# A change to a kernel

A Trainium2 kernel in raw Bass. Each change is traced through the code before it is run; then its result is given, and at the end why.

## The inputs

From the reference program:

~~~python
kernel_name = 'mk_gnn_resnorm_d2_gnn_r32_5ad580'
~~~

The reference program's inputs, by name, type and shape:

~~~text
x: float32 [3125, 64]
src: int32 [100000]
dst: int32 [100000]
edge_attr_16: float32 [100000, 16]
edge_type_4: int32 [100000]
L0_gnn_W1e: float32 [144, 64]
L0_gnn_b1e: float32 [64]
L0_gnn_W2e: float32 [64, 64]
L0_gnn_b2e: float32 [64]
L0_gnn_W1n: float32 [128, 64]
L0_gnn_b1n: float32 [64]
L0_gnn_W2n: float32 [64, 64]
L0_gnn_b2n: float32 [64]
L1_gnn_W0: float32 [4, 64, 64]
L1_gnn_root0: float32 [64, 64]
L1_gnn_b0: float32 [64]
L1_gnn_W1: float32 [4, 64, 64]
L1_gnn_root1: float32 [64, 64]
L1_gnn_b1: float32 [64]
L1_gnn_W2: float32 [4, 64, 64]
L1_gnn_root2: float32 [64, 64]
L1_gnn_b2: float32 [64]
~~~

## The kernel

This version passes the check below. Parts that the changes do not touch are left out, as marked.

~~~python
from contextlib import ExitStack
import concourse.bass as bass
from concourse import mybir
ALU = mybir.AluOpType
ACT = mybir.ActivationFunctionType
X_AXIS = mybir.AxisListType.X
F32 = mybir.dt.float32
BF16 = mybir.dt.bfloat16
I32 = mybir.dt.int32
U32 = mybir.dt.uint32
I16 = mybir.dt.int16
P = 128
HID = 64
EPS = 1e-5
GT = 8
REC = HID + 4
SRCLOC, PLACE, TYPE, PT = HID, HID + 1, HID + 2, HID + 3
PER_BANK = 512 // REC
SPAN = 2
K3 = 3 * HID
ROWW = 2 * K3
def gnn_kernel(nc, x, src, dst, edge_attr, edge_type, W1e, b1e, W2e, b2e, W1n, b1n, W2n, b2n,
               rel_w, rel_root, rel_b, out):
    N = x.shape[0]
    E, ED = edge_attr.shape
    R = rel_w[0].shape[0]
    NB = -(-N // P)
    NP = NB * P
    LAST = N - (NB - 1) * P
    EP = 125
    EC = E // EP
    EG = EC // GT
    NS = -(-NB // SPAN)
    KEYS = NB * NS
    NG = -(-((E + KEYS * (P - 1)) // P + NB * (GT - 1)) // GT)
    NG += -NG % 4
    NT = NG * GT
    QUADS = NG // 4
    TP = NT // P
    GP = NG // 2
    BANKS = -(-NB // PER_BANK)
    CH = -(-NB // 4)
# ... lines 43 to 48 stand in the diff
    ends_d = nc.dram_tensor("ends_d", [1, KEYS], F32, kind="Internal").ap()
    rows_d = nc.dram_tensor("rows_d", [2, NT, P], BF16, kind="Internal").ap()
    recs_by_group = recs.rearrange("(g p j) w -> p g (j w)", p=P, j=GT)
# ... lines 52 to 54 left out
    with ExitStack() as ctx:
# ... lines 56 to 59 left out
        def sem(name):
            return ctx.enter_context(nc.semaphore(name))
        ident = sb("ident", [P, P])
        ident_b = sb("ident_b", [P, P], BF16)
        ones = sb("ones", [P, P])
        before = sb("before", [P, P])
        not_before = sb("not_before", [P, P])
        iota_i = sb("iota_i", [P, 512], I32)
        iota_f = sb("iota_f", [P, P])
# ... lines 69 to 80 left out
        we8 = sb("we8", [P, GT, HID])
# ... lines 82 to 105 left out
        goff = sb("goff", [1, NG * 3], I32)
        WORDS = 27200
        arena = sb("arena", [P, WORDS])
        def carve(at, words, dt=F32, parts=P):
            assert at + words <= WORDS
            ap = arena[0:parts, at:at + words]
            return (ap if dt == F32 else ap.bitcast(dt)), at + words
        at = 0
        hist, at = carve(at, EC * NS, parts=NB)
        hist_v = hist.rearrange("k (e s) -> k e s", s=NS)
        meta, at = carve(at, 4 * EC, parts=EP)
        meta = meta.rearrange("p (e w) -> p e w", w=4)
        src_i, at = carve(at, EC, I32, EP)
        dst_i, at = carve(at, EC, I32, EP)
        type_i, at = carve(at, EC, I32, EP)
        part_i, at = carve(at, EC, I32, EP)
        block_b, at = carve(at, EC // 2, BF16, EP)
        span_b, at = carve(at, EC // 2, BF16, EP)
        ones_e, at = carve(at, EC // 2, BF16, EP)
# ... lines 125 to 130 left out
        b_hot, at = carve(at, GT * NB // 2, BF16, EP)
        b_hot = b_hot.rearrange("p (e k) -> p e k", k=NB)
        s_hot = []
        for s in range(2):
            t, at = carve(at, GT * NS // 2, BF16, EP)
# ... lines 136 to 147 stand in the diff
        addr_out, rec_out, ea, ea_t = [], [], [], []
        for s in range(2):
# ... lines 150 to 157 left out
        no_edge, at = carve(at, GT * REC)
        no_edge = no_edge.rearrange("p (j w) -> p j w", w=REC)
        ends_b, at = carve(at, KEYS)
        ends_scratch, at = carve(at, KEYS)
        row_ends = ends_b.rearrange("p (k s) -> p k s", s=NS)[:, 0:NB - 1, NS - 1]
        passed, at = carve(at, TP * (NB - 1))
        passed = passed.rearrange("p (j k) -> p j k", k=NB - 1)
        gpassed, at = carve(at, 2 * (NB - 1))
        gpassed = gpassed.rearrange("p (j k) -> p j k", k=NB - 1)
        at = 0
        row_in, rec_in, ohT, oh, z, msg = [], [], [], [], [], []
# ... lines 169 to 181 left out
        for s in range(2):
            t, at = carve(at, GT * HID)
            z.append(t.rearrange("p (j f) -> p j f", f=HID))
# ... lines 185 to 190 stand in the diff
        mean_n = mean_n.rearrange("p (b w) -> p b w", b=NB)
        rows_sb, at = carve(at, TP * P, BF16)
        rows_sb = rows_sb.rearrange("q (m c p) -> q m c p", m=2, p=P)
        at = loops_at
        oh4, gb, part_sum, agg_t = [], [], [], []
# ... lines 196 to 207 stand in the diff
            agg_t.append(t.rearrange("p (b m n) -> p b m n", b=4, m=2))
        tiles_i = sb("tiles_i", [NB, NS], I32)
        tiles_f = sb("tiles_f", [NB, NS])
# ... lines 211 to 214 left out
        first = sb("first", [NB, NS])
# ... lines 216 to 221 left out
        sums = ps("sums", [P, BANKS * 512])
        sums_v = sums[:].rearrange("p (a b) -> p a b", a=BANKS)
        gat = ps("gat", [P, 2048])
        work = [gat[:, 512 * k:512 * k + 512] for k in range(4)]
        accp = [sums[:, 1024 * s:1024 * s + 1024] for s in range(2)]
        hot_turned = gat[:, 0:512].bitcast(BF16)
        same = gat[:, 512:1536]
        found = gat[:, 1536:2048]
        ea_turned_ps = sums[:, 0:512]
        term_ps = [sums[:, 512 + 512 * s:1024 + 512 * s] for s in range(2)]
# ... lines 232 to 245 left out
        recs_blank = sem("recs_blank")
# ... lines 247 to 259 left out
        hots_t_out = sem("hots_t_out")
        same_mm = sem("same_mm")
# ... lines 262 to 267 stand in the diff
        term_e_mm = sem("term_e_mm")
        rec_made = sem("rec_made")
# ... lines 270 to 272 left out
        meta_kept = sem("meta_kept")
# ... lines 274 to 306 left out
        rec_loaded = [sem(f"rec_loaded{s}") for s in range(4)]
        rows_loaded = [sem(f"rows_loaded{s}") for s in range(4)]
# ... lines 309 to 320 stand in the diff
            return n + 1 + PRE
        def group_loop(eng, body):
            body(0, 0)
            with eng.Fori(0, QUADS - 1) as i:
                for u in range(1, 5):
                    body(4 * i + u, u)
            for g in range(NG - 3, NG):
                body(g, g % 4)
# ... lines 329 to 343 left out
        def _(sp):
            for t, a in ((dst_i, dst), (src_i, src), (type_i, edge_type)):
                sp.dma_start(t, a.rearrange("(p e) -> p e", p=EP)).then_inc(edges_in, 16)
            sp.wait_ge(zeroed, 1)
            sp.dma_start(xn[:, 0:NB - 1, :],
                         x[0:(NB - 1) * P, :].rearrange("(b p) f -> p b f", p=P)).then_inc(x_in, 16)
            sp.dma_start(xn[0:LAST, NB - 1, :], x[(NB - 1) * P:N, :]).then_inc(x_in, 16)
            attr = edge_attr.rearrange("(p e) f -> p (e f)", p=EP)
            def load_attr(g, s):
                sp.wait_ge(ea_turned, done(g - 2))
# ... lines 354 to 359 stand in the diff
            sp.dma_start(ends_b, ends_d.to_broadcast([P, KEYS])).then_inc(ends_in, 16)
            with sp.Fori(1, EG // 2) as i:
                for s in range(2):
                    load_attr(2 * i + s, s)
            sp.wait_ge(tables_made, 2)
            sp.dma_start(offsets[0:1, :], off_i[:]).then_inc(tables_in, 16)
            sp.dma_start(goff[0:1, :], goff_i[0:GP, :, :].rearrange("g j w -> g (j w)")).then_inc(tables_in, 16)
            for s in range(2):
                sp.wait_ge(rec_stored[s], 16 * GT * (EG // 2))
            with sp.Fori(0, QUADS) as i:
                for u in range(4):
                    sp.wait_ge(meta_kept, done(4 * i + u - 4))
# ... lines 372 to 374 left out
            sp.wait_ge(rows_cast, TP // 2)
# ... lines 376 to 378 left out
            sp.wait_ge(meta_kept, done(NG - 1))
            sp.wait_ge(rows_stored, 32)
            for l in range(2 * LAYERS):
                with sp.Fori(0, QUADS) as i:
                    for u in range(4):
                        n = l * NG + 4 * i + u
                        sp.wait_ge(ohT_made, done(n - 4))
                        m = 2 if l < LAYERS else 1
                        sp.dma_start(row_in[u][:, 0:m, :],
                                     rows_by_group[0:m, bass.ds(4 * i + u, 1), :].rearrange("m a e -> a m e")
                                     .to_broadcast([P, m, GT * P])).then_inc(rows_loaded[u], 16)
# ... lines 390 to 395 stand in the diff
            sp.wait_ge(normed, 2)
            sp.dma_start(out[0:(NB - 1) * P, :].rearrange("(b p) f -> p b f", p=P),
                         hn[:, 0:NB - 1, :]).then_inc(stored, 16)
            sp.dma_start(out[(NB - 1) * P:N, :], hn[0:LAST, NB - 1, :]).then_inc(stored, 16)
            sp.wait_ge(stored, 32)
        @block.gpsimd
        def _(pool):
            pool.memset(ident[:], 0.0).then_inc(pool_step, 1)
            pool.memset(ones[:], 1.0).then_inc(pool_step, 1)
# ... lines 405 to 415 left out
            pool.wait_ge(recs_blank, 16)
# ... lines 417 to 424 left out
            pool.wait_ge(meta_kept, done(NG - 1))
            for l in range(LAYERS):
                with pool.Fori(0, QUADS) as i:
                    for u in range(4):
                        n = l * NG + 4 * i + u
# ... lines 430 to 436 stand in the diff
            pool.wait_ge(tables_in, 32)
            for k in range(LAYERS):
# ... lines 439 to 442 left out
                pool.memset(acc, 0.0).then_inc(acc_zeroed, 1)
                pool.wait_ge(acc_zeroed, k + 1)
                with pool.Fori(0, QUADS) as i:
                    for u in range(4):
                        m = k * NG + 4 * i + u
                        reg = pool.alloc_register(f"acc_at{k}_{u}")
                        pool.load([reg], goff[0:1, bass.ds(3 * (4 * i + u) + 2, 1)])
# ... lines 450 to 463 stand in the diff
            act.dma_start(w_ab[:, HID:2 * HID], W1e[HID:2 * HID, :]).then_inc(weights_in, 16)
            act.dma_start(b1e_all[:], b1e.partition_broadcast(P)).then_inc(weights_in, 16)
# ... lines 466 to 471 left out
            for c in range(CHUNKS):
                act.wait_ge(hist_mm, c + 1)
                act.copy(hist[:, HC * NS * c:HC * NS * (c + 1)], work[c % 4][0:NB, 0:HC * NS]).then_inc(hist_out, 1)
# ... lines 475 to 481 left out
            def turn_state(t):
                for c in range(CH):
                    w = P * len(chunk(c))
                    act.wait_ge(turn_mm, CH * t + c + 1)
                    act.copy(cat[0:HID, 512 * c:512 * c + w], work[c % 2][0:HID, 0:w]).then_inc(turn_out, 1)
            def split_terms(l):
                for c in range(CH + 1):
# ... lines 489 to 494 left out
                    if c > 0:
                        n = len(chunk(c - 1))
# ... lines 497 to 509 stand in the diff
                rank_copies(s, s)
            with act.Fori(1, EG // 2) as i:
# ... lines 512 to 515 left out
            with act.Fori(0, QUADS) as i:
                for u in range(4):
                    act.wait_ge(meta_loaded[u], 16 * i + 16)
                    act.copy(meta_t[:, bass.ds(GT * (4 * i + u), GT), :], rec_in[u][:, :, HID:REC]
                             ).then_inc(meta_kept, 1)
# ... lines 521 to 524 left out
            for l in range(2 * LAYERS):
                if 0 < l < LAYERS:
                    split_terms(l)
                if l >= LAYERS:
                    k = l - LAYERS
                    if k == 0:
                        act.wait_ge(var_ready, 1)
# ... lines 532 to 551 stand in the diff
                        act.wait_ge(mean_turned, CH * l + c + 1)
                        act.copy(mean_t[:, 512 * c:512 * c + w], work[c % 2][0:HID + 1, 0:w]).then_inc(mean_t_out, 1)
                    for c in range(CH):
                        w = P * len(chunk(c))
                        act.wait_ge(agg_mm, CH * l + c + 1)
                        act.copy(cat[HID:P, 512 * c:512 * c + w], work[2 + c % 2][HID:P, 0:w]).then_inc(agg_out, 1)
                    for c in range(CH):
                        w = P * len(chunk(c))
                        act.wait_ge(hidden_mm, CH * l + c + 1)
                        act.activation(hidden[:, 512 * c:512 * c + w], work[c % 2][0:HID, 0:w], ACT.Silu,
                                       bias=b1n_c[:, 0:1]).then_inc(hidden_out, 1)
# ... lines 563 to 572 left out
            act.activation(stat[:, 2, :], stat[:, 1, :], ACT.Sqrt, bias=eps[:, 0:1],
                           scale=1.0 / HID).then_inc(sd_ready, 1)
        @block.tensor
        def _(pe):
# ... lines 577 to 588 left out
            def turn_hots(g):
                pe.wait_ge(hots_made, g + 1)
                for j in range(GT):
                    ins = pe.transpose(hot_turned[0:NB, j * P:j * P + EP], b_hot[:, j, :], ident_b[0:EP, 0:EP])
                ins.then_inc(hots_turned, 1)
            pe.wait_ge(hist_out, CHUNKS)
            turn_hots(0)
            pe.wait_ge(rows_counted, 1)
            pe.matmul(small_ps[0:NB, 0:1], before[0:NB, 0:NB], row_tiles[:], start=True, stop=True
# ... lines 598 to 652 stand in the diff
                        pe.wait_ge(turn_out, CH * t + c - 1)
                    for m, b in enumerate(chunk(c)):
                        ins = pe.transpose(work[c % 2][0:HID, m * P:(m + 1) * P], state[:, b, :], ident[:])
# ... lines 656 to 665 left out
            pe.wait_ge(rec_made, EG)
# ... lines 667 to 670 left out
            pe.wait_ge(meta_kept, done(NG - 1))
# ... lines 672 to 681 left out
            def load_off(tab, first_at, count, top):
                names[0] += 1
                regs = [pe.alloc_register(f"off{names[0]}_{j}") for j in range(count)]
                pe.load(regs, tab[0:1, bass.ds(first_at, count)])
                return regs, [pe.snap(r, min_val=0, max_val=t) for r, t in zip(regs, top)]
            for l in range(2 * LAYERS):
# ... lines 688 to 694 left out
                else:
                    k = l - LAYERS
                    if k == 0:
                        pe.wait_ge(rel_in, 16 * 6 * LAYERS)
                        pe.wait_ge(state_ready, CH * LAYERS)
# ... lines 700 to 708 left out
                        pe.wait_ge(layer_out, k)
# ... lines 710 to 716 stand in the diff
                    if l < LAYERS:
# ... lines 718 to 726 stand in the diff
                        ins = pe.matmul(at, ohT[s][:, 1, j * P:(j + 1) * P], table_next[:, bass.ds(off[j], K3)],
                                        start=False, stop=l >= LAYERS)
                        if l < LAYERS:
                            ins = pe.matmul(at, ohT[s][:, 2, j * P:(j + 1) * P],
# ... lines 731 to 768 stand in the diff
                        if c >= 2:
# ... lines 770 to 820 left out
        def _(dve):
            steps = [0]
            def step(ins):
                steps[0] += 1
                ins.then_inc(dve_step, 1)
                dve.wait_ge(dve_step, steps[0])
# ... lines 827 to 846 left out
            dve.tensor_copy(ident_b[:], ident[:]).then_inc(consts_cast, 1)
# ... lines 848 to 862 left out
            def rank_hots(g, s):
                cols = bass.ds(GT * g, GT)
                dve.tensor_tensor(b_hot, block_b[:, cols].unsqueeze(2).to_broadcast([EP, GT, NB]),
                                  iota_b[0:EP, 0:NB].unsqueeze(1).to_broadcast([EP, GT, NB]), ALU.is_equal)
# ... lines 867 to 872 stand in the diff
            step(dve.tensor_scalar(part_i, dst_i, P - 1, None, ALU.bitwise_and))
            dve.tensor_copy(meta[:, :, PLACE - HID], part_i)
# ... lines 875 to 890 left out
            dve.wait_ge(row_start_mm, 1)
# ... lines 892 to 899 stand in the diff
                dve.tensor_tensor(behind[:, :, 0:EP],
                                  same[0:EP, :].rearrange("p (j e) -> p j e", e=P)[:, :, 0:EP],
                                  not_before[0:EP, 0:EP].unsqueeze(1).to_broadcast([EP, GT, EP]),
# ... lines 903 to 915 stand in the diff
                                                 in1=bits_i, op0=ALU.bitwise_and, op1=ALU.bitwise_or))
                kept(6, dve.tensor_scalar(slot_i, slot_i, 7, GT - 1, ALU.logical_shift_right, ALU.bitwise_and))
                if loaded is not None:
                    dve.wait_ge(rec_stored[s], loaded)
                dve.tensor_tensor(addr_out[s], bits_i, slot_i, ALU.bitwise_or).then_inc(rank_step, 1)
                dve.tensor_copy(rec_out[s][:, :, HID:REC], meta[:, bass.ds(GT * g, GT), :])
                dve.wait_ge(term_e_mm, g + 1)
                dve.wait_ge(rank_step, STEPS * g + STEPS)
                dve.tensor_tensor(rec_out[s][:, :, 0:HID],
                                  term_ps[s][0:EP, :].rearrange("p (j f) -> p j f", j=GT),
                                  b1e_all[0:EP, :].unsqueeze(1).to_broadcast([EP, GT, HID]),
                                  ALU.add).then_inc(rec_made, 1)
# ... lines 928 to 948 left out
            dve.tensor_scalar(goff_i[:, :, 2], gblk_f[:], float(R * HID), None, ALU.mult).then_inc(tables_made, 1)
            with dve.Fori(1, EG // 2 - 1) as i:
                for s in range(2):
                    rank(2 * i + s, s, 16 * GT * i)
# ... lines 953 to 959 stand in the diff
                    if c < CH:
                        n = len(chunk(c))
                        dve.wait_ge(split_high, CH * l + c + 1)
                        dve.tensor_tensor(rest[:, 4 * c:4 * c + n, :, :],
                                          work[c % 4][:, 0:P * n].rearrange("p (b m f) -> p b m f", b=n, m=2),
                                          table[:, 4 * c:4 * c + n, :, 0, :], ALU.subtract).then_inc(split_rest, 1)
# ... lines 966 to 990 left out
            for l in range(2 * LAYERS):
                if 0 < l < LAYERS:
                    split_terms(l)
                if l >= LAYERS:
                    k = l - LAYERS
                    if k == 0:
                        for c in range(ROOTS):
                            n = min(8, NB - 8 * c)
                            dve.wait_ge(back_mm, c + 1)
                            dve.tensor_tensor(v[:, 8 * c:8 * c + n, :],
                                              work[c % 2][:, 0:n * HID].rearrange("p (b f) -> p b f", b=n),
                                              xn[:, 8 * c:8 * c + n, :], ALU.add).then_inc(back_out, 1)
# ... lines 1003 to 1005 left out
                        dve.wait_ge(rel_in, 16 * 6 * LAYERS)
# ... lines 1007 to 1009 left out
                def transposed_hots(g, u, i, l=l):
                    n = l * NG + g
                    s = u % 2
                    dve.wait_ge(rows_loaded[u % 4], nth_use(l, i, u) if not isinstance(g, int)
                                else 16 * (QUADS * l + g // 4 + 1))
                    dve.wait_ge(gathered, done(2 * (n - 2) + 1))
# ... lines 1016 to 1022 left out
                    ins.then_inc(ohT_made, 1)
                def messages(g, u, i, l=l):
                    n = l * NG + g
# ... lines 1026 to 1045 stand in the diff
                    dve.wait_ge(summed, done(n - 2))
                    for j in range(GT):
# ... lines 1048 to 1062 stand in the diff
                        transposed_hots(g + 1, u + 1, i)
                    if l < LAYERS:
# ... lines 1065 to 1072 stand in the diff
                    dve.wait_ge(summed, done(l * NG + NG - 1))
                    if l == 0:
# ... lines 1075 to 1085 left out
                    for c in range(BANKS):
                        bs = bank_blocks(c)
                        ins = dve.tensor_tensor(mean_n[:, bs[0]:bs[-1] + 1, 0:HID], bank_view(sums_v, c, 0, HID),
# ... lines 1089 to 1091 left out
                    for c in range(CH):
                        w = P * len(chunk(c))
                        dve.wait_ge(delta_mm, CH * l + c + 1)
                        at = cat[0:HID, 512 * c:512 * c + w]
# ... lines 1096 to 1102 stand in the diff
                        at = acc[:, R * HID * b:R * HID * e].rearrange("p (b r f) -> p b r f", r=R, f=HID)
                        dve.tensor_tensor(at, at, inv_cnt[:, b:e, :].unsqueeze(3).to_broadcast([P, e - b, R, HID]),
                                          ALU.mult).then_inc(agg_ready, 1)
                    to = v[:] if k == LAYERS - 1 else hn
# ... lines 1107 to 1121 left out
def kernel(**inputs):
# ... lines 1123 to 1128 left out
    for name in _INS:
        a = _np.ascontiguousarray(inputs[name])
        arrays[f"in_{name}_dram"] = a
        args.append(nc.dram_tensor(f"in_{name}_dram", a.shape, _mybir.dt.from_np(a.dtype), kind="ExternalInput").ap())
# ... lines 1133 to 1136 left out
~~~

## The check

Each version is built for the chip and then run in the instruction-level simulator with its race detector on. The run must end, and the outputs must be finite and agree with the reference within bounds. A version can fail by a data race, a semaphore race, a deadlock, NaN or inf, wrong values, a read of memory that it has not written, or a refusal by the build. The simulator fills memory that was never written with NaN and refuses most reads of bytes that still belong to an earlier tile.

## Change 1, to the kernel above

~~~diff
--- before.py
+++ after.py
@@ -43,6 +43,7 @@
     ROOTS = -(-NB // 8)
     LAYERS = 3
     HC = 32
+    POOL_HOTS = GT // 2
     CHUNKS = EC // HC
     assert EP * EC == E and EG % 2 == 0 and GT * ED == P and R == 4 and NT % P == 0 and GP <= P and EC % HC == 0
     recs = nc.dram_tensor("recs", [NT * P, REC], F32, kind="Internal").ap()
@@ -136,12 +137,16 @@
             s_hot.append(t.rearrange("p (e k) -> p e k", k=NS))
         bt_b, at = carve(at, GT * P // 2, BF16, NB)
         bt_b = bt_b.rearrange("k (j e) -> k j e", e=P)
-        bt_f, at = carve(at, GT * P, F32, NB)
-        bt_f = bt_f.rearrange("k (j e) -> k j e", e=P)
+        count_f, at = carve(at, GT * NS, F32, NB)
+        count_f = count_f.rearrange("k (j s) -> k j s", s=NS)
+        count_b = []
+        for s in range(2):
+            t, at = carve(at, GT * 3 * NS // 2, BF16, NB)
+            count_b.append(t.rearrange("k (j m s) -> k j m s", m=3, s=NS))
         behind, at = carve(at, GT * P // 2, BF16, EP)
         behind = behind.rearrange("p (j e) -> p j e", e=P)
-        picked, at = carve(at, GT * NS, F32, EP)
-        picked = picked.rearrange("p (j k) -> p j k", k=NS)
+        picked, at = carve(at, GT * 3 * NS, F32, EP)
+        picked = picked.rearrange("p (j m k) -> p j m k", m=3, k=NS)
         slot_f, at = carve(at, GT, F32, EP)
         slot_i, at = carve(at, GT, I32, EP)
         bits_i, at = carve(at, GT, I32, EP)
@@ -185,6 +190,8 @@
         for s in range(2):
             t, at = carve(at, GT * REC)
             msg.append(t.rearrange("p (j w) -> p j w", w=REC))
+        apart, at = carve(at, (GT - POOL_HOTS) * P)
+        apart = apart.rearrange("p (j n) -> p j n", n=P)
         mean_t, at = carve(at, NP, F32, HID + 1)
         hidden, at = carve(at, NP, F32, HID)
         mean_n, at = carve(at, NB * (HID + 1))
@@ -196,12 +203,12 @@
         for s in range(2):
             t, at = carve(at, GT * R * P // 2, BF16)
             oh4.append(t.rearrange("p (j w) -> p j w", j=GT))
-        for s in range(2):
+        for s in range(4):
             t, at = carve(at, GT * K3 // 2, BF16)
             gb.append(t.rearrange("p (j w) -> p j w", j=GT))
         for s in range(2):
-            t, at = carve(at, R * HID)
-            part_sum.append(t)
+            t, at = carve(at, R * K3)
+            part_sum.append(t.rearrange("p (r w) -> p r w", r=R))
         acc, at = carve(at, NB * R * HID)
         for s in range(2):
             t, at = carve(at, GT * P)
@@ -262,6 +269,7 @@
         behind_made = sem("behind_made")
         rank_mm = sem("rank_mm")
         rank_step = sem("rank_step")
+        count_step = sem("count_step")
         ea_in = [sem(f"ea_in{s}") for s in range(2)]
         ea_turned = sem("ea_turned")
         ea_t_out = sem("ea_t_out")
@@ -309,12 +317,16 @@
         ohT_made = sem("ohT_made")
         gathered = sem("gathered")
         gat_read = sem("gat_read")
+        z_step = sem("z_step")
         z_ready = sem("z_ready")
         msg_ready = sem("msg_ready")
         oh_made = sem("oh_made")
         oh_go = sem("oh_go")
+        apart_made = sem("apart_made")
+        apart_used = sem("apart_used")
         summed = sem("summed")
         acc_read = sem("acc_read")
+        part_step = sem("part_step")
         added = sem("added")
         PRE = 4
         def done(n):
@@ -354,6 +366,8 @@
                 sp.dma_start(ea[s], attr[:, bass.ds(g * P, P)]).then_inc(ea_in[s], 16)
             sp.dma_start(ea[0], attr[:, 0:P]).then_inc(ea_in[0], 16)
             sp.dma_start(ea[1], attr[:, P:2 * P]).then_inc(ea_in[1], 16)
+            sp.dma_start(recs_by_group, no_edge.rearrange("p j w -> p (j w)").unsqueeze(1)
+                         .to_broadcast([P, NG, GT * REC])).then_inc(recs_blank, 16)
             sp.wait_ge(ranks_based, 1)
             sp.dma_start(ends_d.rearrange("a (k s) -> (a k) s", s=NS), tiles_end[:]).then_inc(ends_stored, 16)
             sp.wait_ge(ends_stored, 16)
@@ -390,6 +404,7 @@
                         if l < LAYERS:
                             sp.wait_ge(z_ready, done(n - 4))
                             sp.wait_ge(oh_made, done(n - 4))
+                            sp.wait_ge(apart_used, done(n - 4))
                             sp.dma_start(rec_in[u].rearrange("p j w -> p (j w)"),
                                          recs_by_group[:, bass.ds(4 * i + u, 1), :].rearrange("p a w -> p (a w)")
                                          ).then_inc(rec_loaded[u], 16)
@@ -430,7 +445,7 @@
                         pool.wait_ge(rec_loaded[u], 16 * (QUADS * l + 1) + 16 * i)
                         pool.wait_ge(summed, done(n - 2))
                         pool.sem_inc(oh_go, 1)
-                        for j in range(GT):
+                        for j in range(POOL_HOTS):
                             ins = pool.tensor_scalar(oh[u % 2][:, j, :], iota_f[:], rec_in[u][:, j, PLACE:PLACE + 1],
                                                      None, ALU.is_equal)
                         ins.then_inc(oh_made, 1)
@@ -450,14 +465,19 @@
                         to = pool.snap(reg, min_val=0, max_val=R * HID * (NB - 1))
                         pool.wait_ge(acc_read, done(m))
                         pool.wait_ge(added, done(m - 1))
-                        at = acc[:, bass.ds(to, R * HID)]
-                        pool.tensor_tensor(at, at, part_sum[u % 2], ALU.add).then_inc(added, 1)
+                        at = acc[:, bass.ds(to, R * HID)].rearrange("p (r f) -> p r f", r=R)
+                        part = part_sum[u % 2]
+                        pool.tensor_tensor(part[:, :, 0:HID], part[:, :, 0:HID], part[:, :, HID:2 * HID], ALU.add
+                                           ).then_inc(part_step, 1)
+                        pool.wait_ge(part_step, 2 * m + 1)
+                        pool.tensor_tensor(part[:, :, 0:HID], part[:, :, 0:HID], part[:, :, 2 * HID:K3], ALU.add
+                                           ).then_inc(part_step, 1)
+                        pool.wait_ge(part_step, 2 * m + 2)
+                        pool.tensor_tensor(at, at, part[:, :, 0:HID], ALU.add).then_inc(added, 1)
                         pool.free_register(reg)
         @block.scalar
         def _(act):
             act.wait_ge(zeroed, 1)
-            act.dma_start(recs_by_group, no_edge.rearrange("p j w -> p (j w)").unsqueeze(1)
-                          .to_broadcast([P, NG, GT * REC])).then_inc(recs_blank, 16)
             for i in range(GT):
                 act.dma_start(we8[ED * i:ED * (i + 1), i, :], W1e[2 * HID:2 * HID + ED, :]).then_inc(weights_in, 16)
             act.dma_start(w_ab[:, 0:HID], W1e[0:HID, :]).then_inc(weights_in, 16)
@@ -497,13 +517,12 @@
                         act.wait_ge(split_rest, CH * l + c)
                         act.copy(table[:, 4 * c - 4:4 * c - 4 + n, :, 1, :], rest[:, 4 * c - 4:4 * c - 4 + n, :, :]
                                  ).then_inc(split_mid, 1)
-            for q in (meta_kept, gat_read, msg_ready):
+            for q in (meta_kept, gat_read, msg_ready, apart_used, acc_read):
                 act.sem_inc(q, PRE)
             def rank_copies(g, s):
                 act.wait_ge(hots_turned, g + 1)
                 t = hot_turned[0:NB, :].rearrange("k (j e) -> k j e", e=P)[:, :, 0:EP]
-                act.copy(bt_b[:, :, 0:EP], t)
-                act.copy(bt_f[:, :, 0:EP], t).then_inc(hots_t_out, 1)
+                act.copy(bt_b[:, :, 0:EP], t).then_inc(hots_t_out, 1)
                 act.wait_ge(ea_turned, done(g))
                 act.copy(ea_t[s][:, 0:EP], ea_turned_ps[:, P * s:P * s + EP]).then_inc(ea_t_out, 1)
             for s in range(2):
@@ -532,20 +551,49 @@
                         act.activation(stat[:, 2, :], stat[:, 1, :], ACT.Sqrt, bias=eps[:, 0:1],
                                        scale=1.0 / HID).then_inc(sd_ready, 1)
                     turn_state(1 + k)
-                with act.Fori(0, QUADS) as i:
-                    for u in range(4):
-                        n = l * NG + 4 * i + u
-                        if l < LAYERS:
-                            act.wait_ge(z_ready, done(n))
-                            act.wait_ge(summed, done(n - 2))
-                            act.activation(msg[u % 2][:, :, 0:HID], z[u % 2], ACT.Silu).then_inc(msg_ready, 1)
-                        else:
-                            act.wait_ge(summed, done(n - 2))
-                            for h in range(2):
-                                act.wait_ge(gathered, done(2 * n + h))
-                                act.copy(gb[u % 2][:, 4 * h:4 * h + 4, :],
-                                         gat[:, 1024 * h:1024 * h + 1024].rearrange("p (j w) -> p j w", j=4)
-                                         [:, :, 0:K3]).then_inc(gat_read, 1)
+                def messages(g, u, i, l=l):
+                    n = l * NG + g
+                    act.wait_ge(rec_loaded[u], 16 * (QUADS * l + 1) + 16 * i)
+                    act.wait_ge(summed, done(n - 2))
+                    act.wait_ge(apart_used, done(n - 1))
+                    for j in range(POOL_HOTS, GT):
+                        ins = act.activation(apart[:, j - POOL_HOTS, :], iota_f[:], ACT.Abs,
+                                             bias=rec_in[u][:, j, PLACE:PLACE + 1], scale=-1.0)
+                    ins.then_inc(apart_made, 1)
+                    act.wait_ge(apart_made, n + 1)
+                    act.activation(oh[u % 2][:, POOL_HOTS:GT, :], apart, ACT.Relu, bias=ones[:, 0:1],
+                                   scale=-1.0).then_inc(apart_used, 1)
+                    act.wait_ge(z_ready, done(n))
+                    act.activation(msg[u % 2][:, :, 0:HID], z[u % 2], ACT.Silu).then_inc(msg_ready, 1)
+                def keep_gathered(g, u, l=l):
+                    n = l * NG + g
+                    act.wait_ge(summed, done(n - 4))
+                    for h in range(2):
+                        act.wait_ge(gathered, done(2 * n + h))
+                        act.copy(gb[u % 4][:, 4 * h:4 * h + 4, :],
+                                 gat[:, 1024 * h:1024 * h + 1024].rearrange("p (j w) -> p j w", j=4)
+                                 [:, :, 0:K3]).then_inc(gat_read, 1)
+                def keep_sums(g, u, l=l):
+                    n = l * NG + g
+                    act.wait_ge(summed, done(n))
+                    act.wait_ge(added, done(n - LAYERS * NG - 2))
+                    act.copy(part_sum[u % 2], accp[u % 2].rearrange("p (r w) -> p r w", r=R)[:, :, 0:K3]
+                             ).then_inc(acc_read, 1)
+                if l < LAYERS:
+                    with act.Fori(0, QUADS) as i:
+                        for u in range(4):
+                            messages(4 * i + u, u, i)
+                else:
+                    for g in range(4):
+                        if g == 3:
+                            keep_sums(0, 0)
+                        keep_gathered(g, g)
+                    with act.Fori(1, QUADS) as i:
+                        for u in range(4):
+                            keep_sums(4 * i + u - 3, u + 1)
+                            keep_gathered(4 * i + u, u)
+                    for g in range(NG - 3, NG):
+                        keep_sums(g, g)
                 if l < LAYERS:
                     for c in range(CH):
                         w = P * len(chunk(c))
@@ -598,55 +646,36 @@
                       ).then_inc(row_start_mm, 1)
             pe.wait_ge(weights_in, 16 * (GT + 9))
             pe.wait_ge(ranks_based, 1)
-            def rank(g, s, last=False):
+            def rank(g, s, loaded, last=False):
                 pe.wait_ge(hots_t_out, g + 1)
                 for j in range(GT):
                     ins = pe.matmul(same[0:EP, j * P:j * P + EP], bt_b[:, j, 0:EP], bt_b[:, j, 0:EP],
                                     start=True, stop=True)
                 ins.then_inc(same_mm, 1)
-                pe.wait_ge(ea_in[s], 8 * (g - s) + 16)
-                pe.wait_ge(ea_t_out, g)
+                pe.wait_ge(ea_in[s], loaded)
+                if not isinstance(g, int) or g >= 2:
+                    pe.wait_ge(ea_t_out, g - 1)
                 pe.transpose(ea_turned_ps[:, P * s:P * s + EP], ea[s], ident[0:EP, 0:EP]).then_inc(ea_turned, 1)
                 pe.wait_ge(behind_made, g + 1)
                 for j in range(GT):
-                    at = found[0:EP, 16 * j:16 * j + NS]
-                    pe.matmul(at, bt_f[:, j, 0:EP], hist[:, bass.ds(NS * GT * g + NS * j, NS)],
-                              start=True, stop=False)
-                    pe.matmul(at, bt_f[:, j, 0:EP], first[:], start=False, stop=False)
-                    ins = pe.matmul(at, behind[:, j, 0:EP], s_hot[s][:, j, :], start=False, stop=True)
+                    at = found[0:EP, HID * j:HID * j + 3 * NS]
+                    pe.matmul(at, bt_b[:, j, 0:EP], count_b[s][:, j, :, :].rearrange("k m s -> k (m s)"),
+                              start=True, stop=False, skip_group_check=True)
+                    ins = pe.matmul(at[:, 0:NS], behind[:, j, 0:EP], s_hot[s][:, j, :], start=False, stop=True,
+                                    skip_group_check=True)
                 ins.then_inc(rank_mm, 1)
+                if not last:
+                    turn_hots(g + 1)
                 pe.wait_ge(ea_t_out, g + 1)
                 pe.matmul(term_ps[s][0:EP, :], ea_t[s][:, 0:EP], we8[:].rearrange("p i f -> p (i f)"),
                           start=True, stop=True).then_inc(term_e_mm, 1)
-                if not last:
-                    turn_hots(g + 1)
-            def rank_first(s):
-                pe.wait_ge(hots_t_out, s + 1)
-                for j in range(GT):
-                    ins = pe.matmul(same[0:EP, j * P:j * P + EP], bt_b[:, j, 0:EP], bt_b[:, j, 0:EP],
-                                    start=True, stop=True)
-                ins.then_inc(same_mm, 1)
-                pe.wait_ge(ea_in[s], 16)
-                pe.transpose(ea_turned_ps[:, P * s:P * s + EP], ea[s], ident[0:EP, 0:EP]).then_inc(ea_turned, 1)
-                pe.wait_ge(behind_made, s + 1)
-                for j in range(GT):
-                    at = found[0:EP, 16 * j:16 * j + NS]
-                    pe.matmul(at, bt_f[:, j, 0:EP], hist[:, NS * (GT * s + j):NS * (GT * s + j) + NS],
-                              start=True, stop=False)
-                    pe.matmul(at, bt_f[:, j, 0:EP], first[:], start=False, stop=False)
-                    ins = pe.matmul(at, behind[:, j, 0:EP], s_hot[s][:, j, :], start=False, stop=True)
-                ins.then_inc(rank_mm, 1)
-                pe.wait_ge(ea_t_out, s + 1)
-                pe.matmul(term_ps[s][0:EP, :], ea_t[s][:, 0:EP], we8[:].rearrange("p i f -> p (i f)"),
-                          start=True, stop=True).then_inc(term_e_mm, 1)
-                turn_hots(s + 1)
             for s in range(2):
-                rank_first(s)
+                rank(s, s, 16)
             with pe.Fori(1, EG // 2 - 1) as i:
                 for s in range(2):
-                    rank(2 * i + s, s)
+                    rank(2 * i + s, s, 16 * i + 16)
             for s in range(2):
-                rank(EG - 2 + s, s, last=s == 1)
+                rank(EG - 2 + s, s, 8 * EG, last=s == 1)
             def turn_state(t, state):
                 for c in range(CH):
                     if c >= 2:
@@ -710,7 +739,7 @@
                     turn_state(1 + k, x1 if k == 0 else hn)
                     pe.wait_ge(turn_out, CH * (2 + k))
                     pe.wait_ge(x_split, k + 1)
-                def gather(g, u, l=l):
+                def gather(g, u, with_sums, l=l):
                     n = l * NG + g
                     s = u % 2
                     regs, off = load_off(offsets, GT * g, GT, [SPAN * ROWW * (NS - 1)] * GT)
@@ -718,9 +747,13 @@
                         dregs, (dst_off,) = load_off(goff, 3 * g, 1, [ROWW * (NB - 1) + K3])
                         regs = regs + dregs
                     pe.wait_ge(ohT_made, done(n))
+                    if l < LAYERS:
+                        pe.wait_ge(z_ready, done(n - 1))
+                    if l >= LAYERS and with_sums:
+                        sums_ready(g - 2)
                     for j in range(GT):
-                        if j % 4 == 0:
-                            pe.wait_ge(gat_read, done(2 * (n - 1) + j // 4))
+                        if l >= LAYERS and j % 4 == 0:
+                            pe.wait_ge(gat_read, done(2 * (n - LAYERS * NG - 1) + j // 4))
                         at = gat[:, 256 * j:256 * j + K3]
                         pe.matmul(at, ohT[s][:, 0, j * P:(j + 1) * P], table_flat[:, bass.ds(off[j], K3)],
                                   start=True, stop=False)
@@ -731,38 +764,56 @@
                                             table_flat[:, bass.ds(dst_off, K3)], start=False, stop=True)
                         if j % 4 == 3:
                             ins.then_inc(gathered, 1)
+                        if l >= LAYERS and with_sums:
+                            sums_piece(g - 2, u - 2, j)
                     for r in regs:
                         pe.free_register(r)
+                def sums_ready(g, l=l):
+                    n = l * NG + g
+                    pe.wait_ge(oh_made, done(n))
+                    pe.wait_ge(gat_read, done(2 * (n - LAYERS * NG) + 1))
+                    pe.wait_ge(acc_read, done(n - LAYERS * NG - 2))
+                def sums_piece(g, u, j, l=l):
+                    s = u % 2
+                    r = j // 2
+                    for t in range(4 * (j % 2), 4 * (j % 2) + 4):
+                        ins = pe.matmul(accp[s][:, 256 * r:256 * r + K3], oh4[s][:, t, r * P:(r + 1) * P],
+                                        gb[u % 4][:, t, :], start=t == 0, stop=t == GT - 1)
+                    if j == GT - 1:
+                        ins.then_inc(summed, 1)
                 def add_up(g, u, l=l):
                     n = l * NG + g
                     s = u % 2
-                    if l < LAYERS:
-                        w = REC if l == 0 else HID
-                        regs, (to,) = load_off(goff, 3 * g + 1, 1, [512 * (BANKS - 1) + REC * (PER_BANK - 1)])
-                        pe.wait_ge(oh_made, done(n))
-                        pe.wait_ge(msg_ready, done(n))
+                    w = REC if l == 0 else HID
+                    regs, (to,) = load_off(goff, 3 * g + 1, 1, [512 * (BANKS - 1) + REC * (PER_BANK - 1)])
+                    pe.wait_ge(oh_made, done(n))
+                    pe.wait_ge(apart_used, done(n))
+                    pe.wait_ge(msg_ready, done(n))
+                    for j in range(GT):
+                        ins = pe.matmul(sums[:, bass.ds(to, w)], oh[s][:, j, :], msg[s][:, j, 0:w],
+                                        start=False, stop=True, skip_group_check=True)
+                    ins.then_inc(summed, 1)
+                    for r in regs:
+                        pe.free_register(r)
+                if l < LAYERS:
+                    def stage(g, u):
+                        gather(g, u, False)
+                        if not isinstance(g, int) or g > 0:
+                            add_up(g - 1, u - 1)
+                    group_loop(pe, stage)
+                    add_up(NG - 1, NG - 1)
+                else:
+                    gather(0, 0, False)
+                    gather(1, 1, False)
+                    gather(2, 2, True)
+                    gather(3, 3, True)
+                    with pe.Fori(1, QUADS) as i:
+                        for u in range(4):
+                            gather(4 * i + u, 4 + u, True)
+                    for g in range(NG - 2, NG):
+                        sums_ready(g)
                         for j in range(GT):
-                            ins = pe.matmul(sums[:, bass.ds(to, w)], oh[s][:, j, :], msg[s][:, j, 0:w],
-                                            start=False, stop=True, skip_group_check=True)
-                        ins.then_inc(summed, 1)
-                        for r in regs:
-                            pe.free_register(r)
-                    else:
-                        m = n - LAYERS * NG
-                        pe.wait_ge(oh_made, done(n))
-                        pe.wait_ge(gat_read, done(2 * n + 1))
-                        pe.wait_ge(acc_read, done(m - 2))
-                        for r in range(R):
-                            for j in range(GT):
-                                ins = pe.matmul(accp[s][:, 256 * r:256 * r + K3], oh4[s][:, j, r * P:(r + 1) * P],
-                                                gb[s][:, j, :], start=j == 0, stop=j == GT - 1)
-                        ins.then_inc(summed, 1)
-                def stage(g, u):
-                    gather(g, u)
-                    if not isinstance(g, int) or g > 0:
-                        add_up(g - 1, u - 1)
-                group_loop(pe, stage)
-                add_up(NG - 1, NG - 1)
+                            sums_piece(g, g, j)
                 if l < LAYERS:
                     pe.wait_ge(mean_ready, l + 1)
                     for c in range(CH):
@@ -867,6 +918,17 @@
                 dve.tensor_tensor(s_hot[s], span_b[:, cols].unsqueeze(2).to_broadcast([EP, GT, NS]),
                                   iota_b[0:EP, 0:NS].unsqueeze(1).to_broadcast([EP, GT, NS]), ALU.is_equal
                                   ).then_inc(hots_made, 1)
+            def rank_counts(g, s):
+                def kept(k, ins):
+                    ins.then_inc(count_step, 1)
+                    dve.wait_ge(count_step, 4 * g + k)
+                high, mid, low = (count_b[s][:, :, m, :] for m in range(3))
+                kept(1, dve.tensor_tensor(count_f, hist_v[:, bass.ds(GT * g, GT), :],
+                                          first[:].unsqueeze(1).to_broadcast([NB, GT, NS]), ALU.add))
+                kept(2, dve.tensor_copy(high, count_f))
+                kept(3, dve.tensor_tensor(count_f, count_f, high, ALU.subtract))
+                kept(4, dve.tensor_copy(mid, count_f))
+                dve.tensor_tensor(low, count_f, mid, ALU.subtract)
             rank_hots(0, 0)
             step(dve.tensor_scalar(part_i, src_i, SPAN * P - 1, None, ALU.bitwise_and))
             step(dve.tensor_copy(meta[:, :, SRCLOC - HID], part_i))
@@ -892,8 +954,9 @@
             step(dve.tensor_copy(row_start[:], small_ps[0:NB, 0:1]))
             step(dve.tensor_scalar(tiles_end[:], tiles_end[:], row_start[:, 0:1], None, ALU.add))
             step(dve.tensor_tensor(first[:], tiles_end[:], tiles_f[:], ALU.subtract))
-            dve.tensor_scalar(first[:], first[:], float(P), None, ALU.mult)
+            step(dve.tensor_scalar(first[:], first[:], float(P), None, ALU.mult))
             dve.tensor_tensor(tiles_end[:, NS - 1:NS], row_start[:], row_tiles[:], ALU.add).then_inc(ranks_based, 1)
+            rank_counts(0, 0)
             STEPS = 7
             def rank(g, s, loaded=None, last=False):
                 dve.wait_ge(same_mm, g + 1)
@@ -903,13 +966,15 @@
                                   ALU.mult).then_inc(behind_made, 1)
                 if not last:
                     rank_hots(g + 1, 1 - s)
+                    rank_counts(g + 1, 1 - s)
                 dve.wait_ge(rank_mm, g + 1)
                 def kept(k, ins):
                     ins.then_inc(rank_step, 1)
                     dve.wait_ge(rank_step, STEPS * g + k)
-                kept(1, dve.tensor_tensor(picked, found[0:EP, 0:16 * GT].rearrange("p (j k) -> p j k", k=16)
-                                          [:, :, 0:NS], s_hot[s], ALU.mult))
-                kept(2, dve.tensor_reduce(slot_f, picked, X_AXIS, ALU.add))
+                kept(1, dve.tensor_tensor(picked, found[0:EP, :].rearrange("p (j k) -> p j k", k=HID)
+                                          [:, :, 0:3 * NS].rearrange("p j (m k) -> p j m k", m=3),
+                                          s_hot[s].unsqueeze(2).to_broadcast([EP, GT, 3, NS]), ALU.mult))
+                kept(2, dve.tensor_reduce(slot_f, picked.rearrange("p j m k -> p j (m k)"), X_AXIS, ALU.add))
                 kept(3, dve.tensor_copy(slot_i, slot_f))
                 kept(4, dve.tensor_scalar(bits_i, slot_i, P - 1, 3, ALU.bitwise_and, ALU.logical_shift_left))
                 kept(5, dve.scalar_tensor_tensor(out=bits_i, in0=slot_i, scalar=((1 << 21) - 1) & ~(GT * P - 1),
@@ -953,7 +1018,7 @@
             for s in range(2):
                 rank(EG - 2 + s, s, 16 * GT * (EG // 2 - 1), last=s == 1)
             dve.wait_ge(rec_made, EG)
-            for q in (ohT_made, z_ready, acc_read):
+            for q in (ohT_made, z_ready):
                 dve.sem_inc(q, PRE)
             def split_terms(l):
                 for c in range(CH + 1):
@@ -1026,20 +1091,24 @@
                     s = u % 2
                     rec = rec_in[u % 4]
                     dve.wait_ge(msg_ready, done(n - 2))
-                    for h in range(2):
-                        dve.wait_ge(gathered, done(2 * n + h))
-                        dve.tensor_reduce(z[s][:, 4 * h:4 * h + 4, :],
-                                          gat[:, 1024 * h:1024 * h + 1024].rearrange("p (j w) -> p j w", j=4)
-                                          [:, :, 0:K3].rearrange("p j (k f) -> p j f k", k=3),
-                                          X_AXIS, ALU.add).then_inc(gat_read, 1)
                     dve.wait_ge(rec_loaded[u % 4], nth_use(l, i, u) if not isinstance(g, int)
                                 else 16 * (QUADS * l + g // 4 + 1))
                     if l == 0:
                         dve.wait_ge(summed, done(n - 2))
                         dve.tensor_tensor(msg[s][:, :, HID:REC], iota_r[:].unsqueeze(1).to_broadcast([P, GT, R]),
                                           rec[:, :, TYPE:TYPE + 1].to_broadcast([P, GT, R]), ALU.is_equal)
-                    dve.wait_ge(gat_read, done(2 * n + 1))
-                    dve.tensor_tensor(z[s], z[s], rec[:, :, 0:HID], ALU.add).then_inc(z_ready, 1)
+                    parts = gat[:].rearrange("p (j w) -> p j w", j=GT)
+                    for h in range(2):
+                        tiles = slice(4 * h, 4 * h + 4)
+                        dve.wait_ge(gathered, done(2 * n + h))
+                        dve.tensor_tensor(z[s][:, tiles, :], parts[:, tiles, 0:HID], rec[:, tiles, 0:HID], ALU.add
+                                          ).then_inc(z_step, 1)
+                    for k in range(1, 3):
+                        dve.wait_ge(z_step, 3 * n + 1 + k)
+                        ins = dve.tensor_tensor(z[s], z[s], parts[:, :, k * HID:(k + 1) * HID], ALU.add)
+                        if k == 1:
+                            ins.then_inc(z_step, 1)
+                    ins.then_inc(z_ready, 1)
                 def type_hots(g, u, l=l):
                     n = l * NG + g
                     s = u % 2
@@ -1048,15 +1117,6 @@
                         ins = dve.tensor_scalar(oh4[s][:, j, :], iota_s[:],
                                                 meta_t[:, bass.ds(GT * g + j, 1), PT - HID], None, ALU.is_equal)
                     ins.then_inc(oh_made, 1)
-                def sum_parts(g, u, l=l):
-                    n = l * NG + g
-                    m = n - LAYERS * NG
-                    s = u % 2
-                    dve.wait_ge(summed, done(n))
-                    dve.wait_ge(added, done(m - 2))
-                    dve.tensor_reduce(part_sum[s].rearrange("p (r f) -> p r f", r=R),
-                                      accp[s].rearrange("p (r w) -> p r w", r=R)[:, :, 0:K3]
-                                      .rearrange("p r (k f) -> p r f k", k=3), X_AXIS, ALU.add).then_inc(acc_read, 1)
                 def group(g, u, i):
                     known = isinstance(g, int)
                     if not known or g < NG - 1:
@@ -1065,8 +1125,6 @@
                         messages(g, u, i)
                     else:
                         type_hots(g, u)
-                        if not known or g > 0:
-                            sum_parts(g - 1, u - 1)
                 transposed_hots(0, 0, 0)
                 ring_loop(dve, group)
                 if l < LAYERS:
@@ -1096,7 +1154,6 @@
                         dve.scalar_tensor_tensor(out=at, in0=work[2 + c % 2][0:HID, 0:w], scalar=b2n_c[:, 0:1],
                                                  in1=at, op0=ALU.add, op1=ALU.add).then_inc(state_ready, 1)
                 else:
-                    sum_parts(NG - 1, NG - 1)
                     dve.wait_ge(added, done((k + 1) * NG - 1))
                     for c in range(CH):
                         b, e = chunk(c)[0], chunk(c)[-1] + 1
~~~

### Trace

1. Hunks, in order:
 - POOL_HOTS = 4 is added.
 - In the rank carve, bt_f becomes count_f and count_b[2], and picked triples.
 - apart (512 words) is added. gb goes from 2 to 4 slots and part_sum from 256 to 768 words.
 - New semaphores: count_step, z_step, apart_made, apart_used, part_step.
 - SP: takes the recs_blank DMA from ACT, and waits apart_used before rec_in.
 - Pool: half of the one-hots, and the three-part sum.
 - ACT: PRE for apart_used and acc_read, no bt_f copy, the other one-hots, gathered copies and sums copies.
 - PE: one rank(), found stride 64, turn_hots moved up, sums pieces placed inside gather.
 - DVE: rank_counts, picked over three parts, z built by adds, sum_parts removed.

2. Space. The relation phase grows by 1536 (gb) + 1024 (part_sum) words, the message phase by 512. `carve` asserts `at + words <= WORDS` with WORDS = 27200. loops_at and some of the carves are in omitted lines, so no total can be formed. This remains an open risk for the build.

3. recs_blank on SP. Who orders no_edge before the read? ACT's only preceding wait was `zeroed` >= 1, and SP has that same `sp.wait_ge(zeroed, 1)` earlier in its stream. The count stays 16 and Pool still waits 16 before storing records. Closed.

4. found layout. sums must span 2048 columns for accp and exactly fills PSUM with gat, so BANKS = 4, NB <= 28 and NS <= 14. 3*NS <= 42 fits stride 64, and the last column is 448 + 42 = 490 < 512, one bank. For each j the start matmul clears the bank's bits and writes 3*NS columns; the next one adds on the first NS of them, whose bits are set. Earlier j's are finished, so the clear costs them nothing, as the Trainium skill's PSUM page says bits are cleared, not data. Operands are all bf16.

5. Precision of the split. count_f is an integer below 2^24. high, mid and low in bf16 carry 8 significant bits each, so the sum is exact; one-hot products and fp32 accumulation keep it so. The behind count falls in part 0 and picked sums all three. picked has three free dims, like the printed `rest` and `acc` operations. Values hold.

6. count_b ordering. rank_counts(g) precedes behind(g) on DVE, and PE waits `behind_made, g + 1` before reading count_b[s]; VectorE is strict FIFO and behind completes after low. Overwrite: rank_counts(g+1, 1-s) follows DVE's wait `rank_mm, g` made in rank(g-1), the last reader. count_step: four increments per g, waits 4g+1..4g+4. `first` now goes through step() before rank_counts(0,0). DVE's wait for hist is in omitted lines, though its own tile counts must already depend on it.

7. PE rank with the weaker `ea_t_out, g - 1`. Does PE transpose into the sums bank while ACT reads the other half? rank(g-1) already waited `ea_t_out, g` before its term matmul, so all reads up to g-1 are done. No conflict. turn_hots(g+1) ahead of the term needs hots_made = g+2, given by rank_hots(g+1) right after behind(g), which does not depend on the term. ACT's next bt_b write follows hots_turned, posted after PE's found matmuls: MATMULs complete in program order. ea_in at i=1 is 32; the last is 8*EG. Consistent.

8. Message phase, z. Per n, z_step gains 2 + 1 = 3; waits are 3n+2 and 3n+3. At n=0 they are 2 and 3. gat is read up to the final add, which posts z_ready; PE waits `z_ready, done(n - 1)` before writing gat (n=0: 4, the PRE). While DVE reads tiles 0-3 (banks 0-1), PE writes banks 2-3. z[s] reuse is held by msg_ready done(n-2). Each add has one PSUM input. Sound.

9. ACT one-hots. |place - iota|, then relu(1 - x), gives 1 on equality and 0 at other integers. bias is [P,1], shapes [P,4,128]. apart reuse: apart_used done(n-1), which is 4 at n=0. apart_made waits n+1. oh reuse: summed done(n-2). PE waits oh_made, apart_used and msg_ready, so both halves of oh are covered. rec_in reuse gains apart_used done(n-4). The rec_loaded formula equals Pool's. A cycle? msg(n) needs summed(n-2), posted in stage n-1 after gather(n-1), which needs only ohT(n-1) and z(n-2). No cycle.

10. Relation phase, PE against ACT.
 - gather(2) issues sums(0), needing gat_read 6 = PRE + 2, met after keep_gathered(0).
 - gather(3) issues sums(1). ACT runs gathered 0, 1, 2, sums(0), gathered 3.
 - At g=4: PE needs acc_read done(0) = 5 for sums(2), given by keep_sums(0); ACT's keep_sums(1) needs summed(1), posted in gather(3).
 - Middle: ACT keep_sums(g-3) then keep_gathered(g); PE at g needs acc_read(g-4), already passed.
 - Tail: the ACT loop ends at NG-4, with NG-3..NG-1 explicit; PE does NG-2 and NG-1 after its loop.
 
 gat_read restarts at relation group 0 in every wait, since message layers no longer post it.

11. Slots and banks there. gb[u % 4] has summed done(n-4); sums reads u-2 modulo 4, matching g-2. Parity of keep_sums(4i+u-3, u+1) agrees. accp[s] is rewritten only after acc_read(m-2); the other s lies in other banks. Each r finishes all eight t before the next r starts in its bank. type_hots(g) waits summed(g-2), posted during gather(g), whose ohT was made in DVE's previous turn; no loop.

12. Pool sums. part_sum is filled on 192 columns by ACT before acc_read(m). part_step gains 2 per m, waits 2m+1 and 2m+2. ACT's refill waits added done(m-2). All operands are SBUF. The removed sum_parts waits (summed, added) reappear in keep_sums, and DVE still waits for the last `added`. acc_read's PRE now comes from ACT, its sole incrementer.

13. Aliases. gb, part_sum and acc move over message-phase buffers. gb is written after `gathered`, itself after PE's state_ready wait. The wait before Pool's acc memset is omitted, so it decides nothing.

14. No printed line yields a fault. The riskiest new access is ACT reading accp while PE writes sums, closed by `pe.wait_ge(acc_read, done(n - LAYERS * NG - 2))`. What remains is the unsummable arena and the omitted acc wait. The forecast is a pass.

Verdict before the run: it passes the check (chance of passing: 77 in 100).

### Result

The version failed with a data race.

~~~text
RaceCondition: Single-core race (core 0)
WRITE(arena) without proper synchronization with prior op READ(arena) which is DVE instruction #114, but this WRITE is only synchronized with DVE instructions through #113.
Prior Instruction I-12326 : DVE TensorTensor wait:S[count_step]>=4 out=[dt.bfloat16@arena_set+42530:[[54400, 25], [39, 8], [1, 13]]] in=[dt.float32@arena_set+21148:[[27200, 25], [1, 104]], dt.bfloat16@arena_set+42517:[[54400, 25], [39, 8], [1, 13]]] op=AluOpType.subtract 
Current Instruction I-12331 : DVE TensorTensor out=[dt.float32@arena_set+21148:[[27200, 25], [1, 104]]] in=[dt.float32@arena_set+104:[[27200, 25], [1, 104]], dt.float32@first_set:[[13, 25], [0, 8], [1, 13]]] op=AluOpType.add  update:S[count_step]++1
~~~

## Trying a fix

The message names two DVE instructions on `arena`. #114, I-12326, subtracts `mid` from `count_f` into `low`; it is the last line of `rank_counts(0, 0)` and its own wait is `count_step` >= 4. I-12331 is the first add of `rank_counts(1, 1)`, which rewrites the single `count_f` at 21148. `kept` counts four instructions a group, so the fourth wait covers the copy to `mid`, #113; the `low` subtraction increments nothing and no wait before I-12331 covers its read. Step 6 counted four increments without asking who finishes the fifth instruction; queue order alone does not satisfy the check. The repair must make that read complete before the next overwrite. Passing it through `kept(5, ...)`, with a stride of five, covers every group; two `count_f` slots would cost arena space.

~~~diff
--- before.py
+++ after.py
@@ -922,5 +922,5 @@
                 def kept(k, ins):
                     ins.then_inc(count_step, 1)
-                    dve.wait_ge(count_step, 4 * g + k)
+                    dve.wait_ge(count_step, 5 * g + k)
                 high, mid, low = (count_b[s][:, :, m, :] for m in range(3))
                 kept(1, dve.tensor_tensor(count_f, hist_v[:, bass.ds(GT * g, GT), :],
@@ -929,5 +929,5 @@
                 kept(3, dve.tensor_tensor(count_f, count_f, high, ALU.subtract))
                 kept(4, dve.tensor_copy(mid, count_f))
-                dve.tensor_tensor(low, count_f, mid, ALU.subtract)
+                kept(5, dve.tensor_tensor(low, count_f, mid, ALU.subtract))
             rank_hots(0, 0)
             step(dve.tensor_scalar(part_i, src_i, SPAN * P - 1, None, ALU.bitwise_and))
~~~

Each group now posts five increments and waits for 5g+1 to 5g+5, so the read of `count_f` for `low` is finished before the next group writes it. All increments and waits of `count_step` lie on DVE in order, so neither a deadlock nor a semaphore race follows. No space is added. The run stopped early, so the later phases are untested; their aliases over the arena and the omitted wait before the memset of `acc` carry the main risk. Chance of passing: 77 in 100.

The patched version passed the check.

The patched version passes, but was not run on a chip. For the check the patch cures the fault: `low` is now waited for before `count_f` is rewritten. It keeps the whole change. From `rank_counts(2, 0)` on, the printed `rank_step` waits already stood between, so there the fifth wait adds order that was not needed. The pass covers the later phases as well.

## Why change 1 failed

The rule comes from the message: for the check, program order on DVE does not order a write after an earlier read. Before the change no such scratch existed; PE read `hist` and `first` directly in its matmuls.

A chip is likely unharmed (not run): the Trainium skill's PSUM page gives VectorE a strict FIFO, and three DVE operations, `behind` and two `rank_hots` comparisons, stand between.

On a chip. Only the checker objects to this; by the code and the pages no harm to the result on a chip follows (not run).

The trace in hindsight. Step 6 went wrong. It wrote "count_step: four increments per g, waits 4g+1..4g+4" and stopped there, although `rank_counts` has five operations. It tested reuse of `count_b[s]` but never of `count_f`, which is single-buffered.

It also leaned on "VectorE is strict FIFO" to say that `behind` finishes after `low`. That helps PE, which waits on `behind_made`; no DVE wait uses it before the next write to `count_f`.

The code showed where to look: `rank_counts(g + 1, 1 - s)` comes before `dve.wait_ge(rank_mm, g + 1)`. For g = 0 no earlier `rank` has run, so no `rank_step` wait stands between. The first calls of `rank` lie in left-out lines, but the message reads `hist` from offset 104, which is GT * NS with NS = 13, so the write belongs to g + 1 = 1. Step 14's "No printed line yields a fault" was therefore false, and the riskiest access that it named was not the one that failed. The arena space that step 2 left open did fit: the simulator ran, and the patched version adds no words.

To carry over. When a chain of same-engine operations is made to wait for each other, check the last one too: for the check, its read of a single-buffered scratch must be covered by some wait, on its own count or on that of a later operation, or by an explicit drain, before the next call overwrites it, on the first trip as well as in steady state.
